# A change to a kernel

A Trainium2 kernel in Tile. Each change is traced through the code before it is run; then its result is given, and at the end why.

## The inputs

From the reference program:

~~~python
kernel_name = 'mk_recurrent_d1_jaxref_r8_1856e0'
~~~

The reference program's inputs, by name, type and shape:

~~~text
L0_attn_x: float32 [2, 1024, 512]
L0_attn_w_qkv: float32 [1536, 512]
L0_attn_b_qkv: float32 [1536]
L0_attn_w_out: float32 [512, 512]
L0_attn_b_out: float32 [512]
L0_ffn_w_gate: float32 [8, 170, 64]
L0_ffn_w_up: float32 [8, 170, 64]
L0_ffn_w_down: float32 [8, 64, 170]
~~~

## The kernel

This version passes the check below. Parts that the changes do not touch are left out, as marked.

~~~python
from contextlib import ExitStack
import numpy as np
import concourse.bass as bass
import concourse.tile as tile
from concourse import mybir
from concourse.masks import make_identity
from concourse._compat import with_exitstack
F32 = mybir.dt.float32
F32R = mybir.dt.float32r
BF16 = mybir.dt.bfloat16
AF = mybir.ActivationFunctionType
ALU = mybir.AluOpType
AX = mybir.AxisListType
PSUM = bass.MemoryType.PSUM
DRAM = bass.MemoryType.DRAM
P = 128
B, S, D = 2, 1024, 512
NT = B * S
H, HD = 32, 16
NG = H // 4
KD = D // P
C8, H8 = D // 8, 170
# ... lines 23 to 25 left out
BIG = 1e30
ROW_M, ROW_A = 16, 17
NR = 68
_TRIPLES = [(1, 2, 3), (1, 4, 5), (1, 7, 6), (2, 4, 6), (2, 5, 7), (3, 4, 7), (3, 6, 5)]
def octonion_terms():
# ... lines 31 to 40 left out
    for (j, i, k), sign in s.items():
        assert (i, k) not in terms
        terms[i, k] = (j, sign)
    assert len(terms) == 64
# ... lines 45 to 65 left out
):
    nc = tc.nc
    const = ctx.enter_context(tc.tile_pool(name="const", bufs=1))
    ident = const.tile([P, P], F32, name="ident")
    make_identity(nc, ident)
    eps = const.tile([P, 1], F32, name="eps")
    nc.gpsimd.memset(eps, EPS)
    xnT = const.tile([P, KD, NT], F32, name="xnT")
    dram = ctx.enter_context(tc.tile_pool(name="dram", bufs=1, space=DRAM))
    gate = dram.tile([NT // P, P, D], F32, name="gate")
    with ExitStack() as ff:
        wpool = ff.enter_context(tc.tile_pool(name="ffw", bufs=1))
        mg = wpool.tile([P, KD, HID], F32R, name="mg")
        mu = wpool.tile([P, KD, HID], F32R, name="mu")
        md = wpool.tile([P, NM, D], F32R, name="md")
        ones = wpool.tile([64, P], F32, name="ones")
        nc.gpsimd.memset(ones, 1.0)
        scale = {n: wpool.tile([P, 3], F32, name=f"sc_{n}") for n in "gud"}
        copies = [0]
        def signed_copy(dst, src, sign):
# ... lines 86 to 89 left out
            elif n == 3:
# ... lines 91 to 93 left out
        with tc.tile_pool(name="prep", bufs=2) as prep, tc.tile_pool(
            name="xin", bufs=6
        ) as xin, tc.tile_pool(name="nat", bufs=1) as natp, tc.tile_pool(
            name="ps_tr", bufs=3, space=PSUM
        ) as ps_tr, tc.tile_pool(name="ps_sum", bufs=2, space=PSUM) as ps_sum:
            def load_weight(src, name):
                w = prep.tile([P, HID], F32, tag="w", name=f"w_{name}", bufs=3)
# ... lines 101 to 103 left out
            def ternary(w, name):
                part = prep.tile([64, 1], F32, tag="part", name=f"part_{name}")
                nc.vector.tensor_reduce(
                    part, w[0:64, :], AX.X, ALU.add, apply_absolute_value=True
                )
                tot = ps_sum.tile([P, 1], F32, tag="tot", name=f"tot_{name}")
                nc.tensor.matmul(tot, lhsT=ones, rhs=part, start=True, stop=True)
                sc = scale[name]
# ... lines 112 to 117 left out
                nc.vector.scalar_tensor_tensor(w, w, sc[:, 1:2], q, ALU.is_gt, ALU.subtract)
            def expand_in(w, m):
                for kt in range(KD):
                    for k in range(8):
                        for r in range(2):
                            j, sign = TERMS[2 * kt + r, k]
                            signed_copy(
                                m[r * 64 : (r + 1) * 64, kt, k * H8 : (k + 1) * H8],
# ... lines 126 to 128 left out
            def expand_down(w):
# ... lines 130 to 139 left out
                for mt in range(NM):
                    fs = min(P, HID - mt * P)
                    pt = ps_tr.tile([P, 512], F32, tag="tr", name=f"ptd_{mt}")
                    for kp in range(4):
                        nc.tensor.transpose(
                            pt[:fs, kp * P : (kp + 1) * P],
                            nat[:, kp, mt * P : mt * P + fs],
                            ident,
                        )
                    nc.scalar.copy(md[:fs, mt, :], pt[:fs, :])
            def layer_norm(t):
                xt = xin.tile([P, D], F32, tag="xt", name=f"xt_{t}")
                nc.sync.dma_start(out=xt, in_=x[t * P : (t + 1) * P, :])
                st = prep.tile([P, 6], F32, tag="st", name=f"st_{t}")
                nc.vector.bn_stats(st, xt)
# ... lines 155 to 159 left out
                nc.vector.reciprocal(rs, sd)
                xn = xin.tile([P, D], F32, tag="xn", name=f"xn_{t}", bufs=3)
                nc.vector.tensor_scalar(xn, xt, mv[:, 0:1], rs, ALU.subtract, ALU.mult)
                pt = ps_tr.tile([P, KD, P], F32, tag="tr", name=f"ptx_{t}")
                for c in range(KD):
                    nc.tensor.transpose(pt[:, c, :], xn[:, c * P : (c + 1) * P], ident)
                nc.scalar.copy(xnT[:, :, t * P : (t + 1) * P], pt)
            al_dram = dram.tile([2, H, S], F32, name="al_dram")
            al = natp.tile([H, S], F32, tag="al", name="al")
            nc.scalar.dma_start(out=al, in_=calibi)
            al2 = natp.tile([H, 2, S], F32R, tag="al2", name="al2")
            nc.vector.tensor_copy(al2[:, 0, :], al)
            nc.vector.tensor_tensor(al2[:, 1, :], al, al2[:, 0, :].bitcast(F32), ALU.subtract)
            for n in range(2):
                nc.sync.dma_start(out=al_dram[n], in_=al2[:, n, :].bitcast(F32))
# ... lines 175 to 187 left out
        with tc.tile_pool(name="xs", bufs=2) as xs, tc.tile_pool(
            name="hid", bufs=3
        ) as hid, tc.tile_pool(name="ps_g", bufs=2, space=PSUM) as ps_g, tc.tile_pool(
            name="ps_u", bufs=2, space=PSUM
        ) as ps_u, tc.tile_pool(name="ps_d", bufs=1, space=PSUM) as ps_d:
            NB = NT // 512
            halves, downs = {}, {}
            def split(tb):
                src = xnT[:, :, tb * 512 : (tb + 1) * 512]
                xh = xs.tile([P, KD, 512], F32R, tag="xh", name=f"xh_{tb}")
                xl = xs.tile([P, KD, 512], F32R, tag="xl", name=f"xl_{tb}")
                nc.gpsimd.tensor_copy(xh, src)
                nc.vector.tensor_tensor(xl, src, xh, ALU.subtract)
                halves[tb] = (xh, xl)
            def gate_up(tb, mt):
                fs = min(P, HID - mt * P)
                rows = slice(mt * P, mt * P + fs)
                pg = ps_g.tile([P, 512], F32, tag="pg", name=f"pg_{tb}_{mt}")
                pu = ps_u.tile([P, 512], F32, tag="pu", name=f"pu_{tb}_{mt}")
                for ps, m in ((pg, mg), (pu, mu)):
                    for kt in range(KD):
                        for n, part in enumerate(halves[tb]):
                            nc.tensor.matmul(
                                ps[:fs, :],
                                lhsT=m[:, kt, rows],
                                rhs=part[:, kt, :],
                                start=(kt == 0 and n == 0),
                                stop=(kt == KD - 1 and n == 1),
                            )
                sg = hid.tile([P, 512], F32, tag="sg", name=f"sg_{tb}_{mt}")
                nc.scalar.activation(sg[:fs, :], pg[:fs, :], AF.Silu, scale=scale["g"][:fs, 0:1])
                h = hid.tile([P, 512], F32, tag="h", name=f"h_{tb}_{mt}")
                nc.vector.scalar_tensor_tensor(
                    h[:fs, :], pu[:fs, :], scale["u"][:fs, 0:1], sg[:fs, :], ALU.mult, ALU.mult
                )
                hh = hid.tile([P, 512], F32R, tag="hh", name=f"hh_{tb}_{mt}")
                hl = hid.tile([P, 512], F32R, tag="hl", name=f"hl_{tb}_{mt}")
                nc.scalar.copy(hh[:fs, :], h[:fs, :])
                nc.gpsimd.tensor_tensor(hl[:fs, :], h[:fs, :], hh[:fs, :], ALU.subtract)
                downs[tb, mt] = (hh, hl)
            def down(tb, mt):
                fs = min(P, HID - mt * P)
                if mt == 0:
                    downs[tb] = [
                        ps_d.tile([P, 512], F32, tag=f"pd{st}", name=f"pd_{tb}_{st}")
                        for st in range(4)
                    ]
                parts = downs.pop((tb, mt))
                for st, pd in enumerate(downs[tb]):
                    for n, part in enumerate(parts):
                        nc.tensor.matmul(
                            pd,
                            lhsT=part[:fs, st * P : (st + 1) * P],
# ... lines 241 to 244 left out
                if mt == NM - 1:
                    for st, pd in enumerate(downs[tb]):
                        ga = hid.tile([P, 512], F32, tag="ga", name=f"ga_{tb}_{st}", bufs=2)
                        nc.scalar.activation(ga, pd, AF.Silu, scale=scale["d"][:, 0:1])
                        nc.sync.dma_start(out=gate[tb * 4 + st], in_=ga)
            split(0)
            work = [(tb, mt) for tb in range(NB) for mt in range(NM)]
            for n, (tb, mt) in enumerate(work):
                if mt == 4 and tb + 1 < NB:
                    split(tb + 1)
                gate_up(tb, mt)
                if n:
                    down(*work[n - 1])
            down(*work[-1])
    aw = ctx.enter_context(tc.tile_pool(name="aw", bufs=1))
    wqp = ctx.enter_context(tc.tile_pool(name="wqp", bufs=1))
    stg = ctx.enter_context(tc.tile_pool(name="stg", bufs=2))
    vp = ctx.enter_context(tc.tile_pool(name="vp", bufs=2))
    pp = ctx.enter_context(tc.tile_pool(name="pp", bufs=2))
    op = ctx.enter_context(tc.tile_pool(name="op", bufs=2))
    wk = ctx.enter_context(tc.tile_pool(name="wk", bufs=2))
    spill = ctx.enter_context(tc.tile_pool(name="spill", bufs=2, space=DRAM))
    ps_e = ctx.enter_context(tc.tile_pool(name="ps_e", bufs=3, space=PSUM))
    ps_x = ctx.enter_context(tc.tile_pool(name="ps_x", bufs=2, space=PSUM))
    ps_o = ctx.enter_context(tc.tile_pool(name="ps_o", bufs=1, space=PSUM))
    ps_m = ctx.enter_context(tc.tile_pool(name="ps_m", bufs=2, space=PSUM))
    NP = NG // 2
    VC = HD + 1
    wq_raw, wq_tiles = {}, {}
    def load_wq(gp):
        t = wqp.tile([P, 2, KD, 2, 4, 32], F32, tag="wqr", name=f"wqr_{gp[0]}_{gp[1]}")
        for n in range(2):
            nc.sync.dma_start(
                out=t[:, n].rearrange("p k w h e -> p (k w h e)"), in_=wqk[2 * gp[1] + n]
            )
        wq_raw[gp] = t
    def compact_wq(gp):
        t = wq_raw.pop(gp)
        w = wqp.tile([P, KD, 2, P], F32, tag="wq", name=f"wq_{gp[0]}_{gp[1]}")
        for n in range(2):
            for k in range(KD):
                nc.gpsimd.tensor_copy(
                    w[:, k, :, n * 64 : (n + 1) * 64].rearrange("p w (h d) -> p w h d", d=HD),
                    t[:, n, k, :, :, 0:HD],
                )
        wq_tiles[gp] = w
    wv_sb = aw.tile([P, KD, D], F32, name="wv_sb")
    nc.scalar.dma_start(out=wv_sb, in_=wv.rearrange("(k p) n -> p k n", p=P))
    load_wq((0, 0))
    bqk_sb = aw.tile([P, 2, NP], F32, name="bqk_sb")
    for n in range(2):
        for i in range(4):
            nc.scalar.dma_start(
                out=bqk_sb[n * 64 + i * HD : n * 64 + (i + 1) * HD, :, :],
                in_=bqk[i * 32 : i * 32 + HD, :].rearrange(
                    "d (w g n) -> d w g n", w=2, n=2
                )[:, :, :, n],
            )
    bv_sb = aw.tile([P, D], F32, name="bv_sb")
    nc.sync.dma_start(out=bv_sb, in_=bv.partition_broadcast(P))
    mask = aw.tile([P, 512], F32, name="mask")
    nc.scalar.dma_start(out=mask, in_=cmask)
    bo_sb = aw.tile([P, D], F32, name="bo_sb")
    nc.sync.dma_start(out=bo_sb, in_=bo.partition_broadcast(P))
    wo_sb = aw.tile([P, KD, D], F32, name="wo_sb")
    nc.scalar.dma_start(out=wo_sb, in_=wo.rearrange("(k p) n -> p k n", p=P))
    ident16 = aw.tile([P, P], BF16, name="ident16")
    make_identity(nc, ident16)
    mask16 = aw.tile([P, P], BF16, name="mask16")
    nc.gpsimd.memset(mask16, 0.0)
    nc.gpsimd.affine_select(
        out=mask16,
        in_=mask16,
        pattern=[[1, P]],
        compare_op=ALU.is_ge,
        fill=-BIG,
        base=0,
        channel_multiplier=-1,
    )
    q_stack, k_stack = [], []
    for n in range(2):
        q = aw.tile([P, 4, S], F32R, name=f"q_stack{n}")
        nc.gpsimd.memset(q[64:66].bitcast(F32), 1.0)
        q_stack.append(q)
        k = aw.tile([P, 4, S], F32R, name=f"k_stack{n}")
# ... lines 330 to 344 stand in the diff
                    rhs=wv_sb[:, c, hh * 256 : (hh + 1) * 256],
# ... lines 346 to 361 stand in the diff
                    for w in range(2)
                ]
# ... lines 364 to 379 stand in the diff
            nc.vector.scalar_tensor_tensor(
                st[:, 1, :], ps, bias, st[:, 0, :].bitcast(F32), ALU.add, ALU.subtract
            )
            nc.sync.dma_start(
                out=parts[b, gp][which][:, :, c * 512 : (c + 1) * 512].rearrange(
                    "l p n -> p l n"
# ... lines 386 to 425 stand in the diff
                nc.vector.tensor_reduce(pm, ps, AX.X, ALU.max)
                return
            scr = wk.tile([P, 512], F32, tag="scr", name=f"scr_{b}_{g}_{t}_{i}", bufs=1)
            nc.vector.tensor_tensor_reduce(
                out=scr[:, :n],
                in0=ps[:, :n],
                in1=mask[:, 512 - n : 512],
                scale=1.0,
                scalar=pm if qc else -3.0e38,
                op0=ALU.add,
                op1=ALU.max,
# ... lines 437 to 640 stand in the diff
    pos = np.arange(1 - S, 1, dtype=np.float32)
    alibi = np.float32(4.0) * (slopes[:, None] * pos[None, :])
    onehot = np.zeros((H, NG, P), np.float32)
    for h in range(H):
        onehot[h, h // 4, 32 * (h % 4) + ROW_A] = 1.0
    mask = np.where(
        np.arange(512)[None, :] - 384 > np.arange(P)[:, None], np.float32(-BIG), np.float32(0.0)
    ).astype(np.float32)
    sel = np.zeros((P, 2, 4, HD), np.float32)
    for i in range(4):
        sel[32 * i + HD, 0, i, :] = 1.0
        for d in range(HD):
            sel[32 * i + d, 1, i, d] = 1.0
    return {
        "cmask": mask,
        "calibi": alibi.astype(np.float32),
        "conehot": onehot.reshape(H, NG * P),
        "csel": sel.reshape(P, 128),
    }
def _layout(i):
    a = {k: np.asarray(v) for k, v in i.items()}
    w, bias = a["L0_attn_w_qkv"], a["L0_attn_b_qkv"]
    wqk = np.zeros((NG, P, KD, 2, 4, 32), w.dtype)
    wqk[..., :HD] = w[: 2 * D].reshape(2, NG, 4, HD, KD, P).transpose(1, 5, 4, 0, 2, 3)
    bqk = np.zeros((4, 32, 2, NG), bias.dtype)
    bqk[:, :HD] = bias[: 2 * D].reshape(2, NG, 4, HD).transpose(2, 3, 0, 1)
    bqk[:, ROW_A, 0, :] = 1.0
    bqk[:, ROW_M, 1, :] = -1.0
    return {
        "x": a["L0_attn_x"].reshape(NT, D),
        "wqk": wqk.reshape(NG, P, KD * 2 * P),
        "wv": w[2 * D :].T,
        "wo": a["L0_attn_w_out"].T,
        "bqk": bqk.reshape(P, 2 * NG),
        "bv": bias[2 * D :],
        "bo": a["L0_attn_b_out"],
        "wg": a["L0_ffn_w_gate"].transpose(2, 0, 1).reshape(C8, HID),
        "wu": a["L0_ffn_w_up"].transpose(2, 0, 1).reshape(C8, HID),
        "wd": a["L0_ffn_w_down"].transpose(1, 0, 2).reshape(C8, HID),
        **_constants(),
    }
def kernel(**inputs):
    import concourse.bacc as bacc
    from concourse.bass_utils import run_bass_kernel_spmd as run
    nc = bacc.Bacc("TRN2", target_bir_lowering=False, num_devices=1)
    arrays, args = {}, []
    for name, v in _layout(inputs).items():
        v = np.ascontiguousarray(v)
        arrays[f"in_{name}_dram"] = v
        args.append(
            nc.dram_tensor(
                f"in_{name}_dram", v.shape, mybir.dt.from_np(v.dtype), kind="ExternalInput"
            ).ap()
        )
    args.append(nc.dram_tensor("out_0_dram", (NT, D), F32, kind="ExternalOutput").ap())
    with tile.TileContext(nc) as tc:
        kernel_body(tc, *args)
    r = run(nc, [arrays], core_ids=[0])
    return r.results[0]["out_0_dram"].reshape(B, S, D)
~~~

## The check

Each version is built for the chip and then run in the instruction-level simulator with its race detector on. The run must end, and the outputs must be finite and agree with the reference within bounds. A version can fail by a data race, a semaphore race, a deadlock, NaN or inf, wrong values, a read of memory that it has not written, or a refusal by the build. The simulator fills memory that was never written with NaN and refuses most reads of bytes that still belong to an earlier tile. Tile gives a tile its slot at its first write; tiles of one tag take their slots in the order in which the code first writes them, while other ready work may be reordered; a deadlock over slots is found when the kernel is built. The race detector takes semaphore waits and drains, with what follows from them, as order. Queue order serves between TensorE's matmuls and transposes, except in the row-tile case below; on another engine it does not order a compute instruction's write after an earlier compute instruction's read, whatever the distance. It also counts as data races, when nothing orders them, two engines on one PSUM bank and 32-partition quadrant, reads included; two matmuls from different row tiles of one tiling mode into one bank and quadrant; and two Pool instructions in which different Q7 cores both read or both write the same 16 partitions, the cores being counted from each operand's start partition. A wait on an engine's compute instruction covers its earlier compute instructions. Most reads of SBUF or PSUM bytes last written under another tensor's name are refused, padding included.

## Change 1, to the kernel above

~~~diff
--- before.py
+++ after.py
@@ -330,15 +330,19 @@
         nc.gpsimd.memset(k[64:68].bitcast(F32), -1.0)
         k_stack.append(k)
     v_tiles, o_tiles, parts = {}, {}, {}
-    def v_steps(b, hh):
-        def clear():
-            v = vp.tile([P, 8, 16 * VC + 16], F32, tag="v", name=f"v_{b}_{hh}")
-            v_tiles[b, hh] = v
-            nc.gpsimd.memset(v, 1.0)
-        def project(kt):
-            v = v_tiles[b, hh]
-            ps = ps_m.tile([P, 512], F32, tag="m", name=f"pv_{b}_{hh}_{kt}")
-            for c in range(KD):
+    def pe(ins):
+        return tc.keep_in_program_order(ins)
+    def v_items(b, hh):
+        box = {}
+        def product(kt, c):
+            if kt == 0 and c == 0:
+                v = vp.tile([P, 8, 16 * VC + 16], F32, tag="v", name=f"v_{b}_{hh}")
+                v_tiles[b, hh] = v
+                nc.gpsimd.memset(v, 1.0)
+            if c == 0:
+                box[kt] = ps_m.tile([P, 512], F32, tag="m", name=f"pv_{b}_{hh}_{kt}")
+            ps = box[kt]
+            pe(
                 nc.tensor.matmul(
                     ps[:, 0:256],
                     lhsT=xnT[:, c, b * S + kt * P : b * S + (kt + 1) * P],
@@ -346,16 +350,25 @@
                     start=(c == 0),
                     stop=(c == KD - 1),
                 )
-            nc.vector.tensor_tensor(
-                v[:, kt, 0 : 16 * VC].rearrange("p (h e) -> p h e", e=VC)[:, :, 0:HD],
-                ps[:, 0:256].rearrange("p (h d) -> p h d", d=HD),
-                bv_sb[:, hh * 256 : (hh + 1) * 256].rearrange("p (h d) -> p h d", d=HD),
-                ALU.add,
-            )
-        return [clear] + [lambda kt=kt: project(kt) for kt in range(8)]
-    def qk_steps(b, gp):
-        def project(which, c):
-            if which == 0 and c == 0:
+            )
+            if c == KD - 1:
+                nc.vector.tensor_tensor(
+                    v_tiles[b, hh][:, kt, 0 : 16 * VC].rearrange("p (h e) -> p h e", e=VC)[
+                        :, :, 0:HD
+                    ],
+                    ps[:, 0:256].rearrange("p (h d) -> p h d", d=HD),
+                    bv_sb[:, hh * 256 : (hh + 1) * 256].rearrange("p (h d) -> p h d", d=HD),
+                    ALU.add,
+                )
+        return [
+            (1024, lambda kt=kt, c=c: product(kt, c), "v" if c == KD - 1 else None)
+            for kt in range(8)
+            for c in range(KD)
+        ]
+    def qk_items(b, gp):
+        box = {}
+        def product(which, c, kt):
+            if (which, c, kt) == (0, 0, 0):
                 compact_wq((b, gp))
                 parts[b, gp] = [
                     spill.tile([2, P, S], F32, tag=f"sp{w}", name=f"sp_{b}_{gp}_{w}")
@@ -364,16 +377,20 @@
                 n = b * NP + gp + 1
                 if n < B * NP:
                     load_wq((n // NP, n % NP))
-            w = wq_tiles[b, gp]
-            ps = ps_m.tile([P, 512], F32, tag="m", name=f"pqk_{b}_{gp}_{which}_{c}")
-            for kt in range(KD):
+            if kt == 0:
+                box["ps"] = ps_m.tile([P, 512], F32, tag="m", name=f"pqk_{b}_{gp}_{which}_{c}")
+            ps = box["ps"]
+            pe(
                 nc.tensor.matmul(
                     ps,
-                    lhsT=w[:, kt, which, :],
+                    lhsT=wq_tiles[b, gp][:, kt, which, :],
                     rhs=xnT[:, kt, b * S + c * 512 : b * S + (c + 1) * 512],
                     start=(kt == 0),
                     stop=(kt == KD - 1),
                 )
+            )
+            if kt < KD - 1:
+                return
             bias = bqk_sb[:, which, gp : gp + 1]
             st = stg.tile([P, 2, 512], F32R, tag="st", name=f"st_{b}_{gp}_{which}_{c}")
             nc.scalar.activation(st[:, 0, :], ps, AF.Identity, bias=bias)
@@ -386,40 +403,43 @@
                 ),
                 in_=st.bitcast(F32),
             )
-        return [lambda w=w, c=c: project(w, c) for w in range(2) for c in range(2)]
-    def fill_steps(b, g):
+        return [
+            (2048, lambda w=w, c=c, kt=kt: product(w, c, kt), "qk" if kt == KD - 1 else None)
+            for w in range(2)
+            for c in range(2)
+            for kt in range(KD)
+        ]
+    def fill(b, g):
         n = (b * NG + g) % 2
-        def step():
-            q, k = parts[b, g // 2]
-            lo = (g % 2) * 64
-            def heads(t, l):
-                return t[l, lo : lo + 64, :].rearrange("(h d) n -> d h n", d=HD)
-            for r in range(4):
-                rows = slice(r * HD, (r + 1) * HD)
-                nc.sync.dma_start(out=q_stack[n][rows].bitcast(F32), in_=heads(q, r // 2))
-                nc.sync.dma_start(out=k_stack[n][rows].bitcast(F32), in_=heads(k, r % 2))
-            nc.sync.dma_start(
-                out=k_stack[n][64:66].bitcast(F32), in_=al_dram[:, 4 * g : 4 * g + 4, :]
-            )
-        return [step]
-    def max_steps(b, g, qc):
+        q, k = parts[b, g // 2]
+        lo = (g % 2) * 64
+        def heads(t, l):
+            return t[l, lo : lo + 64, :].rearrange("(h d) n -> d h n", d=HD)
+        for r in range(4):
+            rows = slice(r * HD, (r + 1) * HD)
+            nc.sync.dma_start(out=q_stack[n][rows].bitcast(F32), in_=heads(q, r // 2))
+            nc.sync.dma_start(out=k_stack[n][rows].bitcast(F32), in_=heads(k, r % 2))
+        nc.sync.dma_start(
+            out=k_stack[n][64:66].bitcast(F32), in_=al_dram[:, 4 * g : 4 * g + 4, :]
+        )
+    def max_items(b, g, qc):
         q, k = q_stack[(b * NG + g) % 2], k_stack[(b * NG + g) % 2]
         tiles = {}
-        def begin():
-            tiles["mx"] = wk.tile([P, 4, 4], F32, tag="mx", name=f"mx_{b}_{g}_{qc}")
-            tiles["part"] = wk.tile([P, 16], F32, tag="part", name=f"mp_{b}_{g}_{qc}")
         def step(tl, i, c):
             if (tl, i, c) == (0, 0, 0):
-                begin()
+                tiles["mx"] = wk.tile([P, 4, 4], F32, tag="mx", name=f"mx_{b}_{g}_{qc}")
+                tiles["part"] = wk.tile([P, 16], F32, tag="part", name=f"mp_{b}_{g}_{qc}")
             t = 4 * qc + tl
             n = 512 if c < qc else (tl + 1) * P
             ps = ps_x.tile([P, 512], F32, tag="x", name=f"s1_{b}_{g}_{t}_{c}_{i}")
-            nc.tensor.matmul(
-                ps[:, :n],
-                lhsT=q[0:66, i, t * P : (t + 1) * P],
-                rhs=k[0:66, i, c * 512 : c * 512 + n],
-                start=True,
-                stop=True,
+            pe(
+                nc.tensor.matmul(
+                    ps[:, :n],
+                    lhsT=q[0:66, i, t * P : (t + 1) * P],
+                    rhs=k[0:66, i, c * 512 : c * 512 + n],
+                    start=True,
+                    stop=True,
+                )
             )
             pm = tiles["part"][:, tl * 4 + i : tl * 4 + i + 1]
             if c < qc:
@@ -437,204 +457,360 @@
                 accum_out=tiles["mx"][:, tl, i : i + 1],
             )
         return [
-            lambda tl=tl, i=i, c=c: step(tl, i, c)
+            (512 if c < qc else (tl + 1) * P, lambda tl=tl, i=i, c=c: step(tl, i, c))
             for tl in range(4)
             for c in range(qc + 1)
             for i in range(4)
         ], tiles
-    def place_steps(b, g, qc, tiles):
+    def split_max(b, g, qc, tiles):
+        mx = tiles["mx"]
+        rm = wk.tile([P, 4, 4, 2], F32, tag="rm", name=f"rm_{b}_{g}_{qc}")
+        tiles["rm"] = rm
+        nc.vector.tensor_copy(rm[:, :, :, 0].bitcast(F32R), mx)
+        nc.vector.tensor_tensor(rm[:, :, :, 1], mx, rm[:, :, :, 0], ALU.subtract)
+    def place_max(b, g, qc, tiles):
         q = q_stack[(b * NG + g) % 2]
-        def split():
-            mx = tiles["mx"]
-            rm = wk.tile([P, 4, 4, 2], F32, tag="rm", name=f"rm_{b}_{g}_{qc}")
-            tiles["rm"] = rm
-            nc.vector.tensor_copy(rm[:, :, :, 0].bitcast(F32R), mx)
-            nc.vector.tensor_tensor(rm[:, :, :, 1], mx, rm[:, :, :, 0], ALU.subtract)
-        def turn():
-            ps = ps_m.tile([P, 512], F32, tag="m", name=f"pm_{b}_{g}_{qc}")
-            for tl in range(4):
+        ps = ps_m.tile([P, 512], F32, tag="m", name=f"pm_{b}_{g}_{qc}")
+        for tl in range(4):
+            pe(
                 nc.tensor.transpose(
                     ps[0:8, tl * P : (tl + 1) * P],
                     tiles["rm"][:, tl].rearrange("p h l -> p (h l)"),
                     ident,
                 )
-            mr = wk.tile([8, 512], F32R, tag="mr", name=f"mr_{b}_{g}_{qc}")
-            nc.scalar.copy(mr, ps[0:8, :])
-            for i in range(4):
-                nc.sync.dma_start(
-                    out=q[66:68, i, qc * 512 : (qc + 1) * 512].bitcast(F32),
-                    in_=mr[2 * i : 2 * i + 2, :].bitcast(F32),
-                )
-        return split, turn
-    def attend_steps(b, g, qc, late):
+            )
+        mr = wk.tile([8, 512], F32R, tag="mr", name=f"mr_{b}_{g}_{qc}")
+        nc.scalar.copy(mr, ps[0:8, :])
+        for i in range(4):
+            nc.sync.dma_start(
+                out=q[66:68, i, qc * 512 : (qc + 1) * 512].bitcast(F32),
+                in_=mr[2 * i : 2 * i + 2, :].bitcast(F32),
+            )
+    p_tiles, po_tiles = {}, {}
+    def width(qc, kt):
+        return 512 - max(0, kt * P - qc * 512)
+    def exp_step(b, g, qc, kt, i):
         n = (b * NG + g) % 2
         q, k = q_stack[n], k_stack[n]
-        last = 4 * qc + 3
-        tiles = {}
-        def scores(kt, i):
-            if i == 0:
-                tiles[kt] = pp.tile([P, 4, 512], F32, tag="p", name=f"p_{b}_{g}_{qc}_{kt}")
-            n0 = max(0, kt * P - qc * 512)
-            w = 512 - n0
-            ps = ps_e.tile([P, 512], F32, tag="e", name=f"s2_{b}_{g}_{qc}_{kt}_{i}")
+        if i == 0:
+            p_tiles[b, g, qc, kt] = pp.tile(
+                [P, 4, 512], F32, tag="p", name=f"p_{b}_{g}_{qc}_{kt}"
+            )
+        w = width(qc, kt)
+        ps = ps_e.tile([P, 512], F32, tag="e", name=f"s2_{b}_{g}_{qc}_{kt}_{i}")
+        pe(
             nc.tensor.matmul(
                 ps[:, :w],
                 lhsT=k[0:NR, i, kt * P : (kt + 1) * P],
-                rhs=q[0:NR, i, qc * 512 + n0 : (qc + 1) * 512],
+                rhs=q[0:NR, i, (qc + 1) * 512 - w : (qc + 1) * 512],
                 start=True,
                 stop=(kt < 4 * qc),
             )
-            if kt >= 4 * qc:
-                nc.tensor.matmul(ps[:, 0:P], lhsT=ident16, rhs=mask16, start=False, stop=True)
-            nc.scalar.activation(tiles[kt][:, i, :w], ps[:, :w], AF.Exp, scale=0.25)
-        def values(kt):
-            if kt == 0:
-                tiles["po"] = ps_o.tile([P, 512], F32, tag="po", name=f"po_{b}_{g}_{qc}")
-            n0 = max(0, kt * P - qc * 512)
-            v = v_tiles[b, g // 4]
-            pr = tiles.pop(kt)
-            for i in range(4):
-                h = (g % 4) * 4 + i
+        )
+        if kt >= 4 * qc:
+            pe(nc.tensor.matmul(ps[:, 0:P], lhsT=ident16, rhs=mask16, start=False, stop=True))
+        nc.scalar.activation(p_tiles[b, g, qc, kt][:, i, :w], ps[:, :w], AF.Exp, scale=0.25)
+    def value_step(b, g, qc, kt):
+        last = 4 * qc + 3
+        if kt == 0:
+            po_tiles[b, g, qc] = ps_o.tile([P, 512], F32, tag="po", name=f"po_{b}_{g}_{qc}")
+        po = po_tiles[b, g, qc]
+        w = width(qc, kt)
+        v = v_tiles[b, g // 4]
+        pr = p_tiles.pop((b, g, qc, kt))
+        for i in range(4):
+            h = (g % 4) * 4 + i
+            pe(
                 nc.tensor.matmul(
-                    tiles["po"][32 * i : 32 * i + 32, n0:512],
+                    po[32 * i : 32 * i + 32, 512 - w : 512],
                     lhsT=v[:, kt, h * VC : h * VC + 32],
-                    rhs=pr[:, i, : 512 - n0],
+                    rhs=pr[:, i, :w],
                     start=(kt == 0),
                     stop=(kt == last),
                 )
-        def copy_out():
+            )
+        if kt == last:
             posb = wk.tile([P, 512], F32, tag="posb", name=f"posb_{b}_{g}_{qc}", bufs=1)
-            nc.scalar.copy(posb, tiles["po"])
-            tiles["posb"] = posb
-        def normalise():
-            if g == 0:
-                o_tiles[b, qc] = op.tile([P, 4, D], F32, tag="o", name=f"o_{b}_{qc}")
-            pt = ps_m.tile([P, 4, 4, 32], F32, tag="m", name=f"pt_{b}_{g}_{qc}")
-            for tl in range(4):
+            nc.scalar.copy(posb, po)
+            po_tiles[b, g, qc] = posb
+    def normalise(b, g, qc):
+        posb = po_tiles.pop((b, g, qc))
+        if g == 0:
+            o_tiles[b, qc] = op.tile([P, 4, D], F32, tag="o", name=f"o_{b}_{qc}")
+        pt = ps_m.tile([P, 4, 4, 32], F32, tag="m", name=f"pt_{b}_{g}_{qc}")
+        for tl in range(4):
+            pe(
                 nc.tensor.transpose(
                     pt[:, tl, :, :].rearrange("p h e -> p (h e)"),
-                    tiles["posb"][:, tl * P : (tl + 1) * P],
+                    posb[:, tl * P : (tl + 1) * P],
                     ident,
                 )
-            rl = wk.tile([P, 4, 4, 1], F32, tag="rl", name=f"rl_{b}_{g}_{qc}")
-            nc.vector.reciprocal(rl, pt[:, :, :, HD : HD + 1])
-            nc.vector.tensor_tensor(
-                o_tiles[b, qc][:, :, g * 64 : (g + 1) * 64].rearrange(
-                    "p t (h d) -> p t h d", d=HD
-                ),
-                pt[:, :, :, 0:HD],
-                rl.to_broadcast([P, 4, 4, HD]),
-                ALU.mult,
-            )
-        def drain():
-            steps, late[:] = list(late), []
-            for s in steps:
-                s()
-        steps = []
-        for kt in range(last + 1):
-            for i in range(4):
-                steps.append(lambda kt=kt, i=i: scores(kt, i))
-            if kt == 0:
-                steps.append(drain)
-            else:
-                steps.append(lambda kt=kt: values(kt - 1))
-        def leave():
-            late.append(lambda: values(last))
-            late.append(copy_out)
-            late.append(normalise)
-        return steps + [leave]
-    def out_steps(b):
-        turned = {}
+            )
+        rl = wk.tile([P, 4, 4, 1], F32, tag="rl", name=f"rl_{b}_{g}_{qc}")
+        nc.vector.reciprocal(rl, pt[:, :, :, HD : HD + 1])
+        nc.vector.tensor_tensor(
+            o_tiles[b, qc][:, :, g * 64 : (g + 1) * 64].rearrange(
+                "p t (h d) -> p t h d", d=HD
+            ),
+            pt[:, :, :, 0:HD],
+            rl.to_broadcast([P, 4, 4, HD]),
+            ALU.mult,
+        )
+    def out_items(b, qc):
+        turned, box = {}, {}
         def turn(t):
             pt = ps_m.tile([P, 512], F32, tag="m", name=f"pot_{b}_{t}")
             for c in range(KD):
-                nc.tensor.transpose(
-                    pt[:, c * P : (c + 1) * P],
-                    o_tiles[b, t // 4][:, t % 4, c * P : (c + 1) * P],
-                    ident,
+                pe(
+                    nc.tensor.transpose(
+                        pt[:, c * P : (c + 1) * P],
+                        o_tiles[b, qc][:, t % 4, c * P : (c + 1) * P],
+                        ident,
+                    )
                 )
             oT = wk.tile([P, KD, P], F32, tag="oT", name=f"oT_{b}_{t}")
             nc.scalar.copy(oT.rearrange("p c q -> p (c q)"), pt)
             turned[t] = oT
-        def step(t):
-            if t == 0:
-                turn(0)
-            if t + 1 < S // P:
-                turn(t + 1)
-            oT = turned.pop(t)
+        def product(t, c):
             n = b * (S // P) + t
-            xt = wk.tile([P, D], F32, tag="xr", name=f"xr_{n}", bufs=1)
-            nc.sync.dma_start(out=xt, in_=x[n * P : (n + 1) * P, :])
-            ga = wk.tile([P, D], F32, tag="ga", name=f"gi_{n}", bufs=1)
-            nc.sync.dma_start(out=ga, in_=gate[n])
-            ps = ps_m.tile([P, 512], F32, tag="m", name=f"pout_{n}")
-            for c in range(KD):
+            if c == 0:
+                xt = wk.tile([P, D], F32, tag="xr", name=f"xr_{n}", bufs=1)
+                nc.sync.dma_start(out=xt, in_=x[n * P : (n + 1) * P, :])
+                ga = wk.tile([P, D], F32, tag="ga", name=f"gi_{n}", bufs=1)
+                nc.sync.dma_start(out=ga, in_=gate[n])
+                ps = ps_m.tile([P, 512], F32, tag="m", name=f"pout_{n}")
+                box["now"] = (xt, ga, ps)
+            xt, ga, ps = box["now"]
+            pe(
                 nc.tensor.matmul(
                     ps,
-                    lhsT=oT[:, c, :],
+                    lhsT=turned[t][:, c, :],
                     rhs=wo_sb[:, c, :],
                     start=(c == 0),
                     stop=(c == KD - 1),
                 )
+            )
+            if c < KD - 1:
+                return
             y = wk.tile([P, D], F32, tag="y", name=f"y_{n}", bufs=1)
             nc.vector.tensor_tensor(y, ps, bo_sb, ALU.add)
             nc.gpsimd.tensor_tensor(y, y, ga, ALU.mult)
             nc.gpsimd.tensor_tensor(y, y, xt, ALU.add)
             nc.sync.dma_start(out=out[n * P : (n + 1) * P, :], in_=y)
-        return [lambda t=t: step(t) for t in range(S // P)]
-    def merge(*lists):
-        keyed = []
-        for n, (steps, end) in enumerate(lists):
-            for k, s in enumerate(steps):
-                keyed.append(((k + 0.5) / len(steps) * end, n, k, s))
-        for _, _, _, s in sorted(keyed, key=lambda e: e[:3]):
-            s()
+        items = []
+        for t in range(4 * qc, 4 * qc + 4):
+            if t % 4 == 0:
+                items.append((512, lambda t=t: turn(t), "t"))
+            if t % 4 < 3:
+                items.append((512, lambda t=t: turn(t + 1), "t"))
+            for c in range(KD):
+                items.append(
+                    (2048, lambda t=t, c=c: product(t, c), "out" if c == KD - 1 else None)
+                )
+        return items
     units = [(b, g, qc) for b in range(B) for g in range(NG) for qc in range(2)]
     NU = len(units)
-    fillers = {u: [] for u in range(-1, NU)}
-    def spread(steps, first, last):
-        first, last = max(first, -1), max(last, -1)
-        for k, s in enumerate(steps):
-            fillers[first + k * (last - first + 1) // len(steps)].append(s)
+    exps = [(u, kt, i) for u in range(NU) for kt in range(4 * units[u][2] + 4) for i in range(4)]
+    vals = [(u, kt) for u in range(NU) for kt in range(4 * units[u][2] + 4)]
+    maxs, mtiles = [], []
+    for u in range(NU):
+        its, t = max_items(*units[u])
+        mtiles.append(t)
+        maxs += [(u, n, len(its), cost, emit) for n, (cost, emit) in enumerate(its)]
+    size = [4 * (1280 + 2048 * qc) for _, _, qc in units]
+    at = [sum(size[:u]) for u in range(NU + 1)]
+    at += [at[-1] + size[0], at[-1] + 2 * size[0]]
+    side = []
+    def add(items, first, last, ok):
+        first, last = max(first, -2), max(last, -0.5)
+        lo, hi = (at[u] if u >= 0 else u * size[1] for u in (first, last))
+        total = sum(it[0] for it in items)
+        done = 0
+        for it in items:
+            side.append((lo + (hi - lo) * done / total, ok, it))
+            done += it[0]
+    E, V, M = [0], [0], [0]
+    normed = set()
+    filled = set()
+    wants = {n: [] for n in range(B * NG)}
+    def unit_of(lst, n):
+        return lst[n][0] if n < len(lst) else NU
     for b in range(B):
         for hh in range(2):
-            u = b * 2 * NG + hh * NG
-            spread(v_steps(b, hh), u - 8, u - 1)
+            n = 2 * b + hh
+            u = 8 * n
+            add(
+                v_items(b, hh),
+                u - 7,
+                u - 1,
+                lambda n=n: n < 2 or unit_of(vals, V[0]) >= 8 * (n - 1),
+            )
         for gp in range(NP):
-            u = b * 2 * NG + 4 * gp
-            spread(qk_steps(b, gp), u - 6, u - 3)
-        for g in range(NG):
-            u = 2 * (b * NG + g)
-            spread(fill_steps(b, g), u - 2, u - 2)
-    tail = []
-    for b in range(B):
-        u = (b + 1) * 2 * NG
-        for k, s in enumerate(out_steps(b)):
-            at = u - 1 + (k + 1) // 3
-            (fillers[at] if at < NU else tail).append(s)
-    for s in fillers[-1]:
-        s()
-    late = []
-    m, tiles = max_steps(*units[0])
-    for s in m:
-        s()
-    for s in place_steps(*units[0], tiles):
-        s()
-    for u in range(NU):
-        m, place = [], ()
-        if u + 1 < NU:
-            m, tiles = max_steps(*units[u + 1])
-            split, turn = place_steps(*units[u + 1], tiles)
-            place = (split, lambda: None, lambda: None, turn)
-        merge(
-            (attend_steps(*units[u], late), 1.0),
-            (m + list(place), 0.8),
-            (fillers[u], 1.0),
-        )
-    for s in late:
-        s()
-    for s in tail:
-        s()
+            n = b * NP + gp
+            u = 4 * n
+            add(
+                qk_items(b, gp),
+                u - 6 if n > 1 else 2 * n - 2,
+                u - 3 if n else -0.5,
+                lambda n=n: n < 2 or 2 * n - 3 in filled,
+            )
+        for qc in range(2):
+            u = (b + 1) * 2 * NG + qc
+            add(out_items(b, qc), u - 1, u, lambda b=b, qc=qc: (b, NG - 1, qc) in normed)
+    order = sorted(range(len(side)), key=lambda n: side[n][0])
+    heads, seen = [], set()
+    for n in order:
+        if n in seen:
+            continue
+        k = n
+        while k > 0 and side[k - 1][2][2] is None:
+            k -= 1
+        while True:
+            if k not in seen:
+                seen.add(k)
+                heads.append(k)
+            if side[k][2][2] is not None:
+                break
+            k += 1
+    side = [side[n] for n in heads]
+    done_qk, due_out = [0], {}
+    now = [0.0]
+    act, dve = [0.0], [0.0]
+    e_free, x_free, m_free = [0.0] * 3, [0.0] * 2, [0.0] * 2
+    o_free = [0.0]
+    p_ready, placed, fill_at = {}, {}, {}
+    turns, norms = [], []
+    HELD = 1e12
+    S_ = [0]
+    def take(pool):
+        pool.sort()
+        return pool
+    def run_act(t, cost):
+        act[0] = max(act[0], t) + cost
+        return act[0]
+    def run_dve(t, cost):
+        dve[0] = max(dve[0], t) + cost
+        return dve[0]
+    qk_done = []
+    def try_fill():
+        n = len(filled)
+        if n >= B * NG or len(qk_done) <= n // 2:
+            return
+        if n >= 2 and unit_of(exps, E[0]) < 2 * (n - 1):
+            return
+        fill(n // NG, n % NG)
+        filled.add(n)
+        fill_at[n] = max(now[0], qk_done[n // 2]) + 8000
+    while E[0] < len(exps) or V[0] < len(vals) or S_[0] < len(side) or norms:
+        try_fill()
+        pos = at[NU + 1]
+        if E[0] < len(exps):
+            u, kt, i = exps[E[0]]
+            pos = at[u] + sum(4 * width(units[u][2], k) for k in range(kt)) + i * width(
+                units[u][2], kt
+            )
+        best = None
+        def offer(ready, rank, go):
+            nonlocal best
+            start = max(ready, now[0])
+            key = (start if start > now[0] + 60 else now[0], rank)
+            if best is None or key < best[0]:
+                best = (key, start, go)
+        if turns:
+            u, ready = turns[0]
+            def go(u=u):
+                turns.pop(0)
+                place_max(*units[u], mtiles[u])
+                now[0] += 500
+                take(m_free)[0] = run_act(now[0] + 100, 600)
+                placed[u] = m_free[0] + 3500
+            offer(max(ready, min(m_free)), 0, go)
+        if norms:
+            u, ready = norms[0]
+            b, g, qc = units[u]
+            if g > 0 or b == 0 or due_out.get((b - 1, qc), 0) == 4:
+                def go(u=u):
+                    norms.pop(0)
+                    normalise(*units[u])
+                    normed.add(units[u])
+                    now[0] += 500
+                    take(m_free)[0] = run_dve(now[0] + 100, 600)
+                offer(max(ready, min(m_free)), 1, go)
+        if V[0] < len(vals) and vals[V[0]] in p_ready:
+            u, kt = vals[V[0]]
+            def go(u=u, kt=kt):
+                value_step(*units[u], kt)
+                V[0] += 1
+                now[0] += 4 * width(units[u][2], kt) * 0.5
+                if kt == 4 * units[u][2] + 3:
+                    o_free[0] = run_act(now[0] + 100, 600)
+                    norms.append((u, o_free[0] + 100))
+            vready = p_ready[u, kt] + 100
+            if kt == 0:
+                vready = max(vready, o_free[0])
+            offer(vready, 2, go)
+        if S_[0] < len(side):
+            due, ok, (cost, emit, kind) = side[S_[0]]
+            if ok():
+                def go(cost=cost, emit=emit, kind=kind):
+                    emit()
+                    S_[0] += 1
+                    now[0] += cost * 0.45
+                    if HELD not in m_free:
+                        take(m_free)[0] = HELD
+                    if kind is None:
+                        return
+                    if kind == "v":
+                        end = run_dve(now[0] + 100, 450)
+                    elif kind == "qk":
+                        end = run_dve(run_act(now[0] + 100, 700), 750)
+                        done_qk[0] += 1
+                        if done_qk[0] % 4 == 0:
+                            qk_done.append(end + 4000)
+                    elif kind == "t":
+                        end = run_act(now[0] + 100, 600)
+                    else:
+                        end = run_dve(now[0] + 100, 700)
+                        n = sum(due_out.values())
+                        key = (n // 8, n % 8 // 4)
+                        due_out[key] = due_out.get(key, 0) + 1
+                    m_free[m_free.index(HELD)] = end
+                offer(0 if HELD in m_free else min(m_free), 3 if pos >= due else 6, go)
+        if M[0] < len(maxs):
+            u, n, count, cost, emit = maxs[M[0]]
+            g = u // 2
+            if g in filled and (n or u < 2 or u - 2 in placed):
+                mpos = at[u] + (at[u + 1] - at[u]) * n / count
+                def go(u=u, n=n, count=count, cost=cost, emit=emit):
+                    emit()
+                    M[0] += 1
+                    now[0] += cost * 0.46
+                    end = run_dve(now[0] + 100, cost * 1.1 + 190)
+                    take(x_free)[0] = end
+                    if n == count - 1:
+                        split_max(*units[u], mtiles[u])
+                        turns.append((u, run_dve(end, 400) + 100))
+                lead = size[1] + size[0] * 0.6
+                rank = 4 if mpos < pos + lead else 5.5
+                offer(max(fill_at[g], min(x_free)), rank, go)
+        if E[0] < len(exps):
+            u, kt, i = exps[E[0]]
+            cell = E[0] // 4
+            if u in placed and V[0] >= cell - 1:
+                def go(u=u, kt=kt, i=i):
+                    b, g, qc = units[u]
+                    w = width(qc, kt)
+                    exp_step(b, g, qc, kt, i)
+                    E[0] += 1
+                    now[0] += w * 0.46 + (100 if kt >= 4 * qc else 0)
+                    end = run_act(now[0] + 100, w * 0.86 + 70)
+                    take(e_free)[0] = end
+                    if i == 3:
+                        p_ready[u, kt] = end
+                offer(max(placed[u] if kt == 0 else 0, min(e_free)), 5, go)
+        assert best is not None
+        now[0] = max(now[0], best[1])
+        best[2]()
 def _constants():
     m = np.arange(1, H + 1, dtype=np.float32) * np.float32(8 / H)
     slopes = (np.float32(1.0) / np.power(np.float32(2.0), m)).astype(np.float32)
~~~

### Trace

1. Hunks in order.
 - `pe(ins)` wraps every TensorE instruction of the changed steps in `tc.keep_in_program_order`. `v_steps` becomes `v_items`: 32 items per `v` tile, with a `ps_m` tile held over four items.
 - `qk_items`: 16 items per group pair, with `box["ps"]` held over four; `compact_wq`, the spill tiles and `load_wq` sit in the first item.
 - `fill` is called directly. `max_items` carries costs. `split_max` and `place_max` are separate (`rm`, `mr`, q rows 66:68).
 - `exp_step`, `value_step`, `normalise` replace `attend_steps` (tags `p`, `e`, `po`, `posb`, `m`). `out_items` is split per `qc`.
 - `merge` and `spread` go; a greedy time model chooses the emission order. Pool sizes stay, and PSUM stays 3+2+1+2 = 8 banks.

2. Can two accumulations hold both `m` slots and starve a transpose? `heads` walks back over items of kind None and forward to the first non-None kind, so each four-item group is contiguous in `side`. Only one group is open. The model puts HELD in one entry of `m_free`; `place_max`, `normalise` take the other. Their readers (`nc.scalar.copy(mr...)`, `reciprocal`, `tensor_tensor`) are emitted in the same call, so that slot frees without the open group finishing. A transpose between two accumulating matmuls goes to another bank, so it clears no bits of the group. Closed.

3. Index check. B*NG = 16 groups, NU = 32 units. `at` has 33 entries, then two more: indices 0..34. The last `out_items(1,1)` has u = 33, range 32..33, in bounds. Negative positions use `u * size[1]`. v(0) becomes -2..-0.5, and qk(0) the same. qk(1) is 0..1, qk(2) 2..5, qk(7) 22..25. The qk ranges are disjoint, so the single `wq` slot is rewritten only after the previous pair's sixteen matmuls are emitted.

4. Spill tiles: those of qk(n-2) are read by fills 2n-4 and 2n-3. The condition `2 * n - 3 in filled` covers both, since fills go in order. For n=2: fill 1, allowed once `qk_done` has one entry. For n=7: fill 11, which needs exps at unit 20, before due unit 22. Closed. The raw `wqr` slot is reloaded after `compact_wq` in the same item.

5. Stacks: fill(n) overwrites stack n%2. The gate `unit_of(exps, E[0]) < 2 * (n - 1)` returns until units 2n-4 and 2n-3 have emitted every score. Fill 2 waits for unit 2; fill 15 for unit 28. Maxima for group g require `g in filled`; scores require `u in placed`. Rows 64:66 of q and 66:68 of k are not touched by the fills, and q rows 66:68 are written by `place_max` before `exp_step` reads 0:68. Every reader thus follows its writer in program order.

6. Is v written before `value_step` reads it? Nothing tests that directly, so the order must come from the model. Unit 0 needs kt 0..3. In the sort, the last qk(0) group starts at 12/16 of the range and v kt=7 at 28/32, so kt 0..6 precede `qk_done[0]`, hence every score. kt=7 has a negative due, so rank 3 at pos 0, long before unit 1. v(1) is due 1..7, needed at unit 8. v(2) is due 9..15, needed at 16; v(3) 17..23, needed at 24. An overdue side item is rank 3 against 5 for a score, with start 0 while its group is open, so pos cannot run a unit ahead unless both `m` slots are busy; as an estimate, those frees lag by under about 1.5 µs, while a unit takes several µs. Holds.

7. v slot reuse: v(2) replaces v(0), read by units 0..7; the gate needs vals at unit 8. v(3) needs 16. Correct for bufs=2.

8. p slots: the score of cell c needs `V[0] >= cell - 1`, so values of cell c-2 are emitted. Cell 0 needs V >= -1, cell 2 needs V >= 1, the last cell 383 needs 382. `p_ready` is set at i == 3, so all four heads are written when values read them.

9. posb has bufs=1: could `value_step(u+1,last)` precede `normalise(u)`? Normalise is rank 1, ready about 800 ns after the last value, while the next unit has at least four cells. The exception is the hold for b == 1, g == 0. Unit 16 needs `due_out[(0,0)] == 4`; out(0,0) is due 15..16 and needs unit 14 normalised. All its groups are rank 3 by pos at[16], while posb of unit 17 comes at pos near at[18]. Unit 17 needs out(0,1), due 16..17, which needs unit 15 normalised, just after at[16]; posb of 18 comes near at[19]. No circular wait through po and posb follows.

10. o tiles, bufs=2: o(1,qc) replaces o(0,qc) only after four "out" items of that key, and n//8, n%8//4 gives (0,0) for 0..3, (0,1) for 4..7. oT, bufs=2: turn(t+1) precedes the products of t, and turn(t+2) follows them; turn(4) follows product 3. xr, gi and y are one buffer each, and their readers are emitted at c=3 before the next c=0.

11. mx and rm, bufs=2: unit u starts when u-2 is placed, so rm(u-2) has been read. `part` is read within the same steps.

12. Can `assert best is not None` fire? Side heads wait on fills, vals or norms. With head v(2) waiting for vals unit 8, qk(2) already supplies groups 4 and 5. With head out(0,0) waiting for norm 14, qk(4) (10..13) and v(2) lie earlier in the order. After the last score, vals, norms and out remain and follow each other. No stall found.

13. `nonlocal best` binds a local of the enclosing body, already assigned; `add` runs before `side` is rebound. `tc.keep_in_program_order` is not printed, and its behaviour cannot be checked. It only orders TensorE in an order shown valid sequentially.

14. Weighing: no fault is established. The riskiest new access is the read of `v` in `value_step`, closed by the rank `3 if pos >= due` with due dates a unit before need; next is posb, closed by rank 1. The forecast is a pass, with residual doubt on the helper and the heuristic order.

Verdict before the run: it passes the check (chance of passing: 82 in 100).

### Result

The version passed the check. It also gave the right result on a Trainium2 chip.

## Why change 1 passed

A near version deadlocked:

~~~text
DeadlockException: Deadlock detected!
Tile xr_1_6634 (needed by I-6635, InstDMACopy from kernel.py::578) is waiting for a slot of tag 'xr' of pool 'wk' (bufs=1); all of that tag's slots are held by xr_0_6469.
Tile gi_1_6636 (needed by I-6637, InstDMACopy from kernel.py::580) is waiting for a slot of tag 'ga' of pool 'wk' (bufs=1); all of that tag's slots are held by gi_0_6471.
Tile v_1_0_4853 (needed by I-4854, InstMemset from kernel.py::341) is waiting for a slot of tag 'v' of pool 'vp' (bufs=2); all of that tag's slots are held by v_0_0_2366, v_0_1_2560.
[cut]
~~~

From that version to this one:

~~~diff
--- before.py
+++ after.py
@@ -623,7 +623,6 @@
     side = []
     def add(items, first, last, ok):
-        first, last = max(first, -2), max(last, -1)
-        lo = at[first] if first >= 0 else first * size[1]
-        hi = at[last] if last >= 0 else 0
+        first, last = max(first, -2), max(last, -0.5)
+        lo, hi = (at[u] if u >= 0 else u * size[1] for u in (first, last))
         total = sum(it[0] for it in items)
         done = 0
@@ -652,6 +651,6 @@
             add(
                 qk_items(b, gp),
-                u - 6,
-                u - 3,
+                u - 6 if n > 1 else 2 * n - 2,
+                u - 3 if n else -0.5,
                 lambda n=n: n < 2 or 2 * n - 3 in filled,
             )
~~~

The place most easily broken is pool `wqp`. It has bufs=1, so `compact_wq((0, 1))` can write its "wq" tile only after all sixteen matmuls of pair (0, 0) have read theirs.

In the near version qk(0) has `u - 6` and `u - 3`, clamped to -2 and -1. qk(1) runs from -2 to 1. Both therefore start at `first * size[1]`, which is -26624. Sorting puts the first group of qk(1) right after the first group of qk(0), with three groups of qk(0) still to come. The new "wq" tile then waits for matmuls that `pe` keeps behind matmuls needing that new tile, which is a cycle.

The printed message names only "xr", "ga" and "v". These are likely waiters downstream. A line for "wq" would stand in the cut part, which is not shown. The rule, bufs=1 with slots given in code order, comes from the code and the check's text.

Here `u - 6 if n > 1 else 2 * n - 2` starts qk(1) at 0. qk(0) ends at -0.5, that is -6656, and its last group starts at -11648. Later pairs run 2..5, 6..9 and so on, so no two overlap. The -0.5 bound on its own was not run. With the old bound qk(0) would end at 0, which by the code is still disjoint from qk(1).

The trace in hindsight. The forecast was right, and step 3 decided it: "The qk ranges are disjoint, so the single `wq` slot is rewritten only after the previous pair's sixteen matmuls". The near version breaks exactly that.

Step 8 is false in "the last cell 383 needs 382". There are 16·4 + 16·8 = 192 cells, so the last is 191 and it needs V >= 190. The argument is unchanged.

Step 6's "under about 1.5 µs" was an estimate from the model's costs, not a derived bound. Step 13 left `tc.keep_in_program_order` open. The result settles that the helper works here, that the assert does not fire, and that the emission order keeps v and posb written and read in order.

To carry over. When a change lets a sorted schedule decide emission order under enforced TensorE program order, compute the first and last due positions of neighbouring producers that share a bufs=1 tag, clamped ones at the start above all, and check that they do not overlap.
